# A change to a kernel

A Trainium2 kernel in raw Bass. Each change is traced through the code before it is run; then its result is given, and at the end why.

## The inputs

From the reference program:

~~~python
kernel_name = 'mk_decoder_preln_d2_seqx_r4_7cac3d'
~~~

The reference program's inputs, by name, type and shape:

~~~text
x: float32 [2, 1024, 256]
ctx_1024: float32 [2, 77, 256]
fside_BxSxS2_0: float32 [2, 1024, 77]
L0_attn_in_proj_w: float32 [1024, 256]
L0_attn_conv_w: float32 [512, 1, 4]
L0_attn_conv_b: float32 [512]
L0_attn_x_proj_w: float32 [48, 512]
L0_attn_dt_proj_w: float32 [512, 16]
L0_attn_dt_proj_b: float32 [512]
L0_attn_A_log: float32 [512, 16]
L0_attn_D: float32 [512]
L0_attn_out_proj_w: float32 [256, 512]
L0_xattn_Wq: float32 [256, 256]
L0_xattn_bq: float32 [256]
L0_xattn_Wk: float32 [256, 256]
L0_xattn_bk: float32 [256]
L0_xattn_Wv: float32 [256, 256]
L0_xattn_bv: float32 [256]
L0_xattn_Wo: float32 [256, 256]
L0_xattn_bo: float32 [256]
L0_xattn_distance_scaling: float32 []
L0_ffn_wg: float32 [256, 8]
L0_ffn_w1: float32 [8, 256, 1024]
L0_ffn_w2: float32 [8, 1024, 256]
L1_attn_ln1_g: float32 [256]
L1_attn_ln1_b: float32 [256]
L1_attn_ln2_g: float32 [256]
L1_attn_ln2_b: float32 [256]
L1_attn_ln3_g: float32 [256]
L1_attn_ln3_b: float32 [256]
L1_attn_w_pot: float32 [256, 2]
L1_attn_b_pot: float32 [2]
L1_attn_w_bk: float32 [2, 256]
L1_attn_b_bk: float32 [256]
L1_attn_w_qkv: float32 [256, 1536]
L1_attn_b_qkv: float32 [1536]
L1_attn_w_out: float32 [512, 256]
L1_attn_b_out: float32 [256]
L1_attn_w_ff1: float32 [256, 1024]
L1_attn_b_ff1: float32 [1024]
L1_attn_w_ff2: float32 [1024, 256]
L1_attn_b_ff2: float32 [256]
L1_xattn_Wq: float32 [256, 256]
L1_xattn_bq: float32 [256]
L1_xattn_Wk: float32 [256, 256]
L1_xattn_bk: float32 [256]
L1_xattn_Wv: float32 [256, 256]
L1_xattn_bv: float32 [256]
L1_xattn_Wo: float32 [256, 256]
L1_xattn_bo: float32 [256]
L1_ffn_gate_w: float32 [8, 256]
L1_ffn_w1: float32 [8, 1024, 256]
L1_ffn_w2: float32 [8, 256, 1024]
L1_ffn_w3: float32 [8, 1024, 256]
~~~

## The kernel

This version passes the check below. Parts that the changes do not touch are left out, as marked.

~~~python
from contextlib import ExitStack
import concourse.bass as bass
from concourse import mybir
from concourse.bass import ds
ALU = mybir.AluOpType
ACT = mybir.ActivationFunctionType
F32 = mybir.dt.float32
BF16 = mybir.dt.bfloat16
F32R = mybir.dt.float32r
U32 = mybir.dt.uint32
AX_X = mybir.AxisListType.X
P = 128
B, S, D = 2, 1024, 256
T = B * S
NT = T // P
TB = S // P
KD = D // P
# ... lines 18 to 20 left out
        self.eng, self.sem, self.n, self.base, self.k = eng, sem, 0, None, 0
# ... lines 22 to 36 left out
        self.base, self.k, self.per = i * per + self.n, 0, per
    def leave(self, trips):
        assert self.k == self.per, (self.k, self.per)
        self.base, self.n = None, self.n + trips * self.per
class LayerNorm:
    def __init__(self, g, ctx, name, src, dst, dstT, banks, gain=None, bias=None, split=None, stats=None, arrived=None):
        nc = g.nc
        self.g, self.src, self.dst, self.dstT, self.banks = g, src, dst, dstT, banks
        self.gain, self.bias, self.split = gain, bias, split
        sem = g.semaphores(name + "_")
        self.chain, self.var_ready, self.std_ready = sem("chain"), sem("var_ready"), sem("std_ready")
        self.xn_ready, self.tp_ready, self.xt_ready = sem("xn_ready"), sem("tp_ready"), sem("xt_ready")
        self.hi_ready, self.lo_ready = sem("hi_ready"), sem("lo_ready")
        if split:
            self.hi, self.lo = split
        sb = lambda n, s: ctx.enter_context(nc.sbuf_tensor(f"{name}_{n}", s, F32))
# ... lines 53 to 59 left out
        ch = Chain(dve, self.chain)
# ... lines 61 to 80 left out
    def dve_low(self, dve, t):
        dve.wait_ge(self.hi_ready, t + 1)
        n = slice(t * P, (t + 1) * P)
        dve.tensor_tensor(self.lo[:, :, n], self.bank_view(t), self.hi[:, :, n].bitcast(F32), ALU.subtract).then_inc(self.lo_ready, 1)
    def bank_view(self, t):
        return self.banks[t % len(self.banks)][:, 0:D].rearrange("p (k n) -> p k n", k=KD)
    def act(self, act):
        self.act_std(act)
        self.act_transposed(act)
    def act_std(self, act):
        act.wait_ge(self.var_ready, 1)
        act.activation(self.std[:, :], self.mv[:, :, 1], ACT.Sqrt, bias=self.g.eps[:, 0:1]).then_inc(self.std_ready, 1)
    def act_transposed(self, act):
# ... lines 94 to 121 stand in the diff
    return pe.matmul(out, al, bh, start=False, stop=last)
class G:
    def __init__(self, nc):
        self.nc, self.made = nc, []
# ... lines 126 to 139 left out
def same_place(nc, name, shape, dtype):
    with nc.sbuf_tensor(name, shape, dtype) as t:
        return t
def setup(g, ctx, a):
    nc = g.nc
    sb = lambda n, s, dt=F32: ctx.enter_context(nc.sbuf_tensor(n, s, dt))
    g.X = sb("X", [P, NT, D])
    g.XTr = same_place(nc, "XTr", [P, KD, T], F32R)
    g.XT = sb("XT", [P, KD, T])
    g.ident = sb("ident", [P, P])
    g.upper = sb("upper", [P, P])
    g.ones = sb("ones", [P, P])
# ... lines 152 to 154 left out
    g.PS = [g.ps[:, i, :] for i in range(8)]
    const_chain = g.semaphores("s_")("const_chain")
    g.x_loaded = [nc.alloc_semaphore(name=f"x_loaded{j}") for j in range(NT // 4)]
    with nc.Block() as block:
# ... lines 159 to 163 left out
        def _(pool):
# ... lines 165 to 170 left out
            ch.add(pool.affine_select(out=g.ident[:, :], in_=g.ident[:, :], compare_op=ALU.not_equal, fill=1.0,
                                      base=0, pattern=[[-1, P]], channel_multiplier=1))
            ch(pool.affine_select(out=g.upper[:, :], in_=g.ones[:, :], compare_op=ALU.is_ge, fill=0.0,
                                  base=0, pattern=[[1, P]], channel_multiplier=-1))
DI, NS, DC, R = 512, 16, 4, 16
# ... lines 176 to 179 left out
TC = W // P
NU = NS * CI
UR, HR, YR, AR, CR = 2, 8, 8, 6, 2
LAG = 5
# ... lines 184 to 187 left out
def mamba(g, a):
    nc = g.nc
    PS = g.PS
    with ExitStack() as ctx:
        sb = lambda n, s, dt=F32: ctx.enter_context(nc.sbuf_tensor(n, s, dt))
        sem = g.semaphores("m_")
# ... lines 194 to 202 left out
        XN = sb("m_XN", [P, TC, D])
# ... lines 204 to 211 left out
        BT = sb("BT", [P, 2, TC, NS])
        ZT = sb("ZT", [P, TC, DI])
        GD = sb("GD", [P, TC, CI, P])
        CB = sb("CB", [P, CR, 4, W])
# ... lines 216 to 224 left out
        rstd_ready, xn_ready = sem("rstd_ready"), sem("xn_ready")
        ones_ready, diag_ready, na_ready = sem("ones_ready"), sem("diag_ready"), sem("na_ready")
        xt_full, xt_ready = sem("xt_full"), sem("xt_ready")
# ... lines 228 to 230 left out
        xp_full, xp_ready, bt_full, bt_ready = sem("xp_full"), sem("xp_ready"), sem("bt_full"), sem("bt_ready")
# ... lines 232 to 724 left out
NH, HD, SK = 16, 16, 77
HALF = NH // 2
HW = HALF * SK
NCH = -(-HW // P)
# ... lines 729 to 733 left out
def attention(g, a, pre, sparse):
    nc = g.nc
    ps, PS = g.ps, g.PS
    with ExitStack() as ctx:
        sb = lambda n, s, dt=F32: ctx.enter_context(nc.sbuf_tensor(pre + n, s, dt))
        sem = g.semaphores(pre)
# ... lines 740 to 752 left out
        zeros = sb("zeros", [P, NCH * P])
        if sparse:
            SC = sb("SC", [P, NT, NH, SK])
# ... lines 756 to 766 left out
        else:
            LB = sb("LB", [P, NT, SK])
            scaling = sb("scaling", [P, 2])
            SC = sb("SC", [P, 2, NH, SK])
# ... lines 771 to 773 left out
        VD = nc.dram_tensor(pre + "values", (B, 2, NCH * P * P), F32).ap()
        loaded, hm, vz = sem("loaded"), sem("hm"), sem("vz")
        ln = LayerNorm(g, ctx, pre + "ln", g.X, XN, g.XT, PS[0:4], stats=g.x_stats)
# ... lines 777 to 796 left out
        with nc.Block() as block:
# ... lines 798 to 1025 left out
            def _(dve):
# ... lines 1027 to 1038 left out
                if sparse:
# ... lines 1040 to 1045 left out
                    def thresholds(half):
                        n = NT * NH // 2
                        R = slice(half * n, (half + 1) * n)
# ... lines 1049 to 1097 left out
                def add_out(i):
                    row = g.X[:, ds(i, 1), :].rearrange("p a (c n) -> p (a c) n", n=P)
# ... lines 1100 to 1162 left out
E = 8
F = 1024
FC = F // P
CAP = T // E
CB = CAP // P
NTE = NT * E
BIG = float(1 << 20)
class Router:
    def __init__(self, g, ctx, pre):
        nc = g.nc
        self.g = g
        sb = lambda n, s, dt=F32: ctx.enter_context(nc.sbuf_tensor(pre + "r_" + n, s, dt))
        sem = g.semaphores(pre + "r_")
        self.sb = sb
        self.wg = sb("wg", [P, KD, E])
        self.L, self.EX, self.A1, self.A2 = (sb(n, [P, NT, E]) for n in ("L", "EX", "A1", "A2"))
        self.TOT, self.CUM, self.first = (sb(n, [P, E, NT]) for n in ("TOT", "CUM", "first"))
        self.OH = sb("OH", [P, NT, E])
        self.PL = sb("PL", [P, NT, E])
        self.e8 = sb("e8", [P, E])
        self.logits_ready, self.exp_in, self.exp_out = sem("logits_ready"), sem("exp_in"), sem("exp_out")
        self.oh_ready, self.count_ready, self.const = sem("oh_ready"), sem("count_ready"), sem("const")
    def pool(self, pool):
        pool.iota(self.e8[:, :], pattern=[[1, E]], base=-E, channel_multiplier=0,
                  allow_small_or_imprecise_dtypes=True).then_inc(self.const, 1)
        pool.memset(self.first[:, :, :], 1.0).then_inc(self.const, 1)
        pool.wait_ge(self.const, 2)
# ... lines 1190 to 1200 stand in the diff
        pe.matmul(self.g.PS[5][:, 0:NTE], self.g.upper[:, :], oh, start=True, stop=True)
        pe.matmul(self.g.PS[6][:, 0:NTE], self.g.ones[:, :], oh, start=True, stop=True).then_inc(self.count_ready, 1)
    def wide(self, x):
        return x.unsqueeze(2).to_broadcast([P, NT, E])
    def row(self, x):
        return x.unsqueeze(1).to_broadcast([P, NT, E])
    def dve_first(self, dve, ch, best, onehot, low):
        ch(dve.tensor_tensor(self.A1[:, :, :], best, self.row(self.e8[:, :]), ALU.mult))
        ch(dve.tensor_reduce(low, self.A1[:, :, :], AX_X, ALU.min))
        ch(dve.tensor_tensor(onehot, self.row(self.e8[:, :]), self.wide(low), ALU.is_equal))
    def dve_places(self, dve, ch):
        dve.sem_inc(self.oh_ready, 1)
        dve.wait_ge(self.count_ready, 1)
        dve.wait_ge(self.const, 3)
        flat = lambda x: x[:, :, :].rearrange("p e t -> p (e t)")
        ch(dve.tensor_copy(self.TOT[:, :, :], self.g.PS[6][:, 0:NTE].rearrange("p (t e) -> p e t", e=E)))
        ch(dve.tensor_tensor_scan(flat(self.CUM), flat(self.first), flat(self.TOT), 0.0, ALU.mult, ALU.add))
        ch(dve.tensor_tensor(self.TOT[:, :, :], self.CUM[:, :, :], self.TOT[:, :, :], ALU.subtract))
        ch(dve.tensor_tensor(self.PL[:, :, :], self.g.PS[5][:, 0:NTE].rearrange("p (t e) -> p t e", e=E),
                             self.TOT[:, :, :].rearrange("p e t -> p t e"), ALU.add))
        ch(dve.tensor_scalar(self.PL[:, :, :], self.PL[:, :, :], 1.0, None, ALU.subtract))
def ffn0(g, a):
    nc, PS = g.nc, g.PS
    with ExitStack() as ctx:
        sb = lambda n, s, dt=F32: ctx.enter_context(nc.sbuf_tensor("f0_" + n, s, dt))
        sem = g.semaphores("f0_")
        WR = 2
        w1, w2 = sb("w1", [P, WR, KD, F]), sb("w2", [P, WR, FC, D])
        XN = sb("XN", [P, NT, D])
        rt = Router(g, ctx, "f0_")
        gate, low, loc, slot, keep, gk, t1 = (sb(n, [P, NT]) for n in ("gate", "low", "loc", "slot", "keep", "gk", "t1"))
        put, get = sb("put", [P, NT], U32), sb("get", [P, NT], U32)
        zeros = sb("zeros", [P, 2 * D])
        DI = sb("DI", [P, 2, CB, D])
        DIT = sb("DIT", [P, 2, 2, KD, CAP], F32R)
# ... lines 1236 to 1238 left out
        EO = sb("EO", [P, 2, CB, D])
        rows_in = nc.dram_tensor("f0_rows_in", (E * CAP, D), F32).ap()
        rows_out = nc.dram_tensor("f0_rows_out", (E * CAP, D), F32).ap()
        ln = LayerNorm(g, ctx, "f0_ln", g.X, XN, g.XT, PS[0:4], stats=g.x_stats)
        chain, wg_loaded = sem("chain"), sem("wg_loaded")
        w_loaded = [sem(f"w_loaded{i}") for i in range(WR)]
        zeroed, cleared = sem("zeroed"), sem("cleared")
        slots_ready, scattered = sem("slots_ready"), sem("scattered")
        di_loaded = [sem(f"di_loaded{i}") for i in range(2)]
        dtp_ready, dit_ready = sem("dtp_ready"), sem("dit_ready")
        h_ready, ht_ready, eo_ready, eo_copied = sem("h_ready"), sem("ht_ready"), sem("eo_ready"), sem("eo_copied")
        stored = [sem(f"stored{i}") for i in range(2)]
        gathered = [sem(f"gathered{i}") for i in range(NT // 4)]
        wh_ready, wl_ready, ditl_ready, hth_ready = sem("wh_ready"), sem("wl_ready"), sem("ditl_ready"), sem("hth_ready")
        added = sem("added")
        with nc.Block() as block:
# ... lines 1255 to 1372 left out
            def _(dve):
# ... lines 1374 to 1377 left out
                lg = PS[4][:, 0:NTE].rearrange("p (t e) -> p t e", e=E)
# ... lines 1379 to 1396 left out
                for e in range(E):
                    for s in range(CB):
                        dve.wait_ge(dit_ready, CB * e + s + 1)
                        rows = slice(s * P, (s + 1) * P)
                        dve.tensor_tensor(DIT[:, 1, e % 2, :, rows], PS[s][:, 0:D].rearrange("p (k n) -> p k n", k=KD),
                                          DIT[:, 0, e % 2, :, rows].bitcast(F32), ALU.subtract).then_inc(ditl_ready, 1)
# ... lines 1403 to 1406 left out
                for t in range(NT):
                    if t % 4 == 0:
                        dve.wait_ge(gathered[t // 4], 16 * 4)
                    dve.scalar_tensor_tensor(g.X[:, t, :], XN[:, t, :], gk[:, t:t + 1], g.X[:, t, :], ALU.mult, ALU.add).then_inc(added, 1)
                    g.keep_stats(dve, g.stats, g.X, added, t)
# ... lines 1412 to 1417 stand in the diff
    with ExitStack() as ctx:
        sb = lambda n, s, dt=F32: ctx.enter_context(nc.sbuf_tensor("f1_" + n, s, dt))
        sem = g.semaphores("f1_")
        WSZ = 2 * KD * F + FC * D
        PART = WSZ // 3
        W = sb("W", [P, 4 * WSZ], F32R)
# ... lines 1424 to 1453 stand in the diff
        stored = [sem(f"stored{i}") for i in range(2)]
        gathered = [sem(f"gathered{i}") for i in range(NT // 4)]
        hi_ready, lo_ready, ditl_ready, htl_ready = sem("hi_ready"), sem("lo_ready"), sem("ditl_ready"), sem("htl_ready")
        added, room_free, out_stored = sem("added"), sem("room_free"), sem("out_stored")
        WPARTS = ("f1_w1", "f1_w3", "f1_w2")
        def high_part(p):
            at = (p // 3 % 2) * 2 * WSZ + p % 3 * PART
            return W[:, at:at + PART]
        def low_part(p):
            at = (p // 3 % 2) * 2 * WSZ + WSZ + p % 3 * PART
            return W[:, at:at + PART]
        with nc.Block() as block:
            @block.sync
            def _(sp):
                sp.dma_start(rt.wg[:, :, :], a["f1_wg"]).then_inc(wg_loaded, 16)
# ... lines 1469 to 1493 stand in the diff
                sp.wait_ge(out_stored, 16 * (NT // 4))
            @block.gpsimd
            def _(pool):
# ... lines 1497 to 1502 stand in the diff
                        pool.dma_start(stage[:, p % 3, :], a[WPARTS[p % 3]][p // 3]).then_inc(w_loaded[p % 3], 16)
                def split(e):
                    for q in range(3):
                        p = 3 * e + q
                        hi, lo = high_part(p), low_part(p)
                        if e == 2:
                            pool.wait_ge(w_first[q], 16 * 3)
                        else:
                            pool.wait_ge(w_loaded[q], 16 * (e - 2))
                        pool.tensor_tensor(hi, stage[:, q, :], zeros[:, 0:1].to_broadcast([P, PART]), ALU.add).then_inc(hi_ready, 1)
                        pool.wait_ge(hi_ready, p + 1)
                        pool.tensor_tensor(lo, stage[:, q, :], hi.bitcast(F32), ALU.subtract).then_inc(lo_ready, 1)
# ... lines 1515 to 1527 stand in the diff
                    pool.wait_ge(eo_ready, last + 1)
# ... lines 1529 to 1554 stand in the diff
                    room = pe.value_load(tabi[0:1, 1, k:k + 1], min_val=0, max_val=2 * WSZ)
                    pe.wait_ge(lo_ready, ex * 3 + 2)
                    pe.wait_ge(ditl_ready, k + 1)
                    for w, ready, used in ((0, h1_ready, sg_ready), (1, h3_ready, hh_ready)):
                        if k >= 1:
                            pe.wait_ge(used, k)
                        for hf in range(2):
                            for kd in range(KD):
                                at = room + (w * KD * F + kd * F + hf * 512)
                                ins = products(pe, PS[2 * w + hf][:, :], DIT[:, 0, k % 2, kd, :], DIT[:, 1, k % 2, kd, :],
# ... lines 1565 to 1587 left out
                pe.sem_inc(eo_ready, 1)
                take_rows(0)
                for k in range(MB + 1):
                    if k >= 1:
                        turn(k - 1)
                    if k + 1 < MB:
                        take_rows(k + 1)
                    if k < MB:
                        now = up(k)
                    if k >= 1:
                        down(k - 1, *before)
# ... lines 1599 to 1618 stand in the diff
                            act.wait_ge(htp_ready, 2 * (k - 1) + hf + 1)
                            act.activation(HT[:, 0, (k - 1) % 2, 4 * hf:4 * hf + 4, :], PS[7 if hf else 4][:, :].rearrange("p (c n) -> p c n", c=4),
                                           ACT.Copy).then_inc(ht_ready, 1)
                    if k + 1 < MB:
                        rows(k + 1)
                    if k < MB:
                        act.wait_ge(h1_ready, k + 1)
# ... lines 1626 to 1654 stand in the diff
                    if banned is not None:
                        ch(dve.tensor_tensor(v3(rt.A1), v3(MK), banned, ALU.mult))
                        ch(dve.tensor_tensor(v3(MK), v3(MK), v3(rt.A1), ALU.subtract))
                    dve.wait_ge(rt.exp_out, q + 1)
# ... lines 1659 to 1707 stand in the diff
                            dve.wait_ge(ht_ready, 2 * (k - 1) + hf + 1)
                            dve.tensor_tensor(HT[:, 1, (k - 1) % 2, 4 * hf:4 * hf + 4, :], PS[7 if hf else 4][:, :].rearrange("p (c n) -> p c n", c=4),
                                              HT[:, 0, (k - 1) % 2, 4 * hf:4 * hf + 4, :].bitcast(F32), ALU.subtract).then_inc(htl_ready, 1)
                    if k + 1 < MB:
                        rows_lo(k + 1)
                    if k < MB:
                        dve.wait_ge(sg_ready, k + 1)
# ... lines 1715 to 1722 stand in the diff
                                dve.wait_ge(added, 8 * j + t % 4 + 1)
                            dve.scalar_tensor_tensor(g.X[:, t, :], GR[:, t, q, :], m[:, t:t + 1], g.X[:, t, :], ALU.mult,
                                                     ALU.add).then_inc(added, 1)
CL = 32
NC = S // CL
PAIRS, HDW = 4, 64
ETA, DT_STEP, FLOOR = 0.1, 0.01, 0.1
GS = 8
NG = CL // GS
def mixer1(g, a):
    nc = g.nc
    with ExitStack() as ctx:
        Hrow = ctx.enter_context(nc.sbuf_tensor("Hrow", [P, NT, D], F32))
        x = Scratch(nc)
        XN = ctx.enter_context(nc.sbuf_tensor("h_XN", [P, NT, D], F32))
        w = MixerWeights(g, ctx)
        POT = same_place(nc, "r_POT", [2, T], F32)
        lo = ctx.enter_context(nc.sbuf_tensor("mix_lo", [P, KD, T], F32R))
# ... lines 1741 to 1747 left out
        sb = lambda n, s, dt=F32: ctx.enter_context(g.nc.sbuf_tensor("mix_" + n, s, dt))
# ... lines 1749 to 1769 left out
    for dst, name in names:
# ... lines 1771 to 1780 left out
            self.sp = sb("sp", [P, 5, CL + NT])
# ... lines 1782 to 1795 left out
def mixer_core(g, a, Hrow, XN, x, POT, w, halves):
    nc, PS, ps = g.nc, g.PS, g.ps
    NP = PAIRS
    NQ = 2 * PAIRS * P
    with ExitStack() as ctx:
        sb = lambda n, s, dt=F32: ctx.enter_context(nc.sbuf_tensor("h_" + n, s, dt))
        sem = g.semaphores("h_")
# ... lines 1803 to 1807 left out
        GR = sb("GR", [3, T])
# ... lines 1809 to 1825 left out
        hi, lo = halves
        CH, Dn, DD, nDi, sp, CT, tm, mx, rc = x.CH, x.Dn, x.DD, x.nDi, x.sp, x.CT, x.tm, x.mx, x.rc
# ... lines 1828 to 1833 left out
        xn_ready, tp_ready, xt_ready = sem("xn_ready"), sem("tp_ready"), sem("xt_ready")
        bp_ready, bp_added, pot_scaled, pot_ready, pot_copied = (
            sem(n) for n in ("bp_ready", "bp_added", "pot_scaled", "pot_ready", "pot_copied"))
# ... lines 1837 to 1854 left out
        xr_ready, xr_turned, hi_ready, lo_ready = sem("xr_ready"), sem("xr_turned"), sem("hi_ready"), sem("lo_ready")
# ... lines 1856 to 1904 left out
                def low_first(k):
                    pool.wait_ge(uh_ready, KD)
                    for c in range(2):
                        n = slice(c * 512, (c + 1) * 512)
                        pool.tensor_tensor(w.l1[:, k, n], w.w1[:, k, n], w.h1[:, k, n].bitcast(F32), ALU.subtract).then_inc(ul_ready, 1)
# ... lines 1910 to 2483 left out
    nc, PS = g.nc, g.PS
    with ExitStack() as ctx:
        sb = lambda n, s, dt=F32: ctx.enter_context(nc.sbuf_tensor("g_" + n, s, dt))
        sem = g.semaphores("g_")
        bf1, bf2, h1, l1, h2, l2 = w.bf1, w.bf2, w.h1, w.l1, w.h2, w.l2
        hi, lo = halves
# ... lines 2490 to 2561 left out
def build(nc, a, out, which=range(6)):
    g = G(nc)
    g.out = out
    with ExitStack() as ctx:
        setup(g, ctx, a)
        g.end_stage()
        for stage in [STAGES[w] for w in which]:
# ... lines 2569 to 2572 left out
        with nc.semaphore("stored") as stored, nc.Block() as block:
# ... lines 2574 to 2639 left out
    rows = r.results[0]["out_rows"]
    return np.ascontiguousarray(rows.transpose(1, 0, 2)).reshape(B, S, D)
~~~

## The check

Each version is built for the chip and then run in the instruction-level simulator with its race detector on. The run must end, and the outputs must be finite and agree with the reference within bounds. A version can fail by a data race, a semaphore race, a deadlock, NaN or inf, wrong values, a read of memory that it has not written, or a refusal by the build. The simulator fills memory that was never written with NaN and refuses most reads of bytes that still belong to an earlier tile.

## Change 1, to the kernel above

~~~diff
--- before.py
+++ after.py
@@ -94,28 +94,32 @@
         if self.dstT is None and not self.split:
             return
         for t in range(NT):
-            act.wait_ge(self.tp_ready, t + 1)
-            bank = self.banks[t % len(self.banks)]
-            if self.split:
-                act.activation(self.hi[:, :, t * P:(t + 1) * P], self.bank_view(t), ACT.Copy).then_inc(self.hi_ready, 1)
-                continue
-            if self.gain is None:
-                act.activation(self.dstT[:, :, t * P:(t + 1) * P],
-                               bank[:, 0:D].rearrange("p (k n) -> p k n", k=KD), ACT.Copy).then_inc(self.xt_ready, 1)
-            else:
-                for k in range(KD):
-                    ins = act.activation(self.dstT[:, k, t * P:(t + 1) * P], bank[:, k * P:(k + 1) * P], ACT.Identity,
-                                         bias=self.bias[:, k:k + 1], scale=self.gain[:, k:k + 1])
-                ins.then_inc(self.xt_ready, 1)
+            self.act_tile(act, t)
+    def act_tile(self, act, t):
+        act.wait_ge(self.tp_ready, t + 1)
+        bank = self.banks[t % len(self.banks)]
+        if self.split:
+            act.activation(self.hi[:, :, t * P:(t + 1) * P], self.bank_view(t), ACT.Copy).then_inc(self.hi_ready, 1)
+            return
+        if self.gain is None:
+            act.activation(self.dstT[:, :, t * P:(t + 1) * P],
+                           bank[:, 0:D].rearrange("p (k n) -> p k n", k=KD), ACT.Copy).then_inc(self.xt_ready, 1)
+        else:
+            for k in range(KD):
+                ins = act.activation(self.dstT[:, k, t * P:(t + 1) * P], bank[:, k * P:(k + 1) * P], ACT.Identity,
+                                     bias=self.bias[:, k:k + 1], scale=self.gain[:, k:k + 1])
+            ins.then_inc(self.xt_ready, 1)
     def pe(self, pe):
         for t in range(NT):
-            pe.wait_ge(self.xn_ready, t + 1)
-            if t >= len(self.banks):
-                pe.wait_ge(self.lo_ready if self.split else self.xt_ready, t + 1 - len(self.banks))
-            bank = self.banks[t % len(self.banks)]
-            for k in range(KD):
-                ins = pe.transpose(bank[:, k * P:(k + 1) * P], self.dst[:, t, k * P:(k + 1) * P], self.g.ident[:, :])
-            ins.then_inc(self.tp_ready, 1)
+            self.pe_tile(pe, t)
+    def pe_tile(self, pe, t):
+        pe.wait_ge(self.xn_ready, t + 1)
+        if t >= len(self.banks):
+            pe.wait_ge(self.lo_ready if self.split else self.xt_ready, t + 1 - len(self.banks))
+        bank = self.banks[t % len(self.banks)]
+        for k in range(KD):
+            ins = pe.transpose(bank[:, k * P:(k + 1) * P], self.dst[:, t, k * P:(k + 1) * P], self.g.ident[:, :])
+        ins.then_inc(self.tp_ready, 1)
 def products(pe, out, ah, al, bh, bl, first, last):
     pe.matmul(out, ah, bh, start=first, stop=False)
     pe.matmul(out, ah, bl, start=False, stop=False)
@@ -1190,11 +1194,14 @@
         pool.memset(self.first[:, :, 0:1], 0.0).then_inc(self.const, 1)
     def pe_logits(self, pe, ln):
         for t in range(NT):
-            pe.wait_ge(ln.xt_ready, t + 1)
-            for kd in range(KD):
-                ins = pe.matmul(self.g.PS[4][:, t * E:(t + 1) * E], self.g.XT[:, kd, t * P:(t + 1) * P], self.wg[:, kd, :],
-                                start=(kd == 0), stop=(kd == KD - 1))
-        ins.then_inc(self.logits_ready, 1)
+            self.pe_logits_tile(pe, ln, t)
+    def pe_logits_tile(self, pe, ln, t):
+        pe.wait_ge(ln.xt_ready, t + 1)
+        for kd in range(KD):
+            ins = pe.matmul(self.g.PS[4][:, t * E:(t + 1) * E], self.g.XT[:, kd, t * P:(t + 1) * P], self.wg[:, kd, :],
+                            start=(kd == 0), stop=(kd == KD - 1))
+        if t == NT - 1:
+            ins.then_inc(self.logits_ready, 1)
     def pe_counts(self, pe):
         pe.wait_ge(self.oh_ready, 1)
         oh = self.OH[:, :, :].rearrange("p t e -> p (t e)")
@@ -1412,6 +1419,7 @@
                 g.keep_stats(dve, g.stats, g.X, added, NT)
     g.x_stats = g.stats
 MB = 2 * T // P + E - 1
+KEPT = 16
 def ffn1(g, a):
     nc, PS = g.nc, g.PS
     I32 = mybir.dt.int32
@@ -1424,30 +1432,45 @@
         stage = sb("stage", [P, 3, PART])
         XN = sb("XN", [P, NT, D])
         rt = Router(g, ctx, "f1_")
-        OH1, OH2, AB, MK = (sb(n, [P, NT, E]) for n in ("OH1", "OH2", "AB", "MK"))
+        OH1, OH2, AB, MK, LG = (sb(n, [P, NT, E]) for n in ("OH1", "OH2", "AB", "MK", "LG"))
         m1, m2, low, mult1, mult2, t1 = (sb(n, [P, NT]) for n in ("m1", "m2", "low", "mult1", "mult2", "t1"))
-        idx = [sb(f"idx{i}", [P, NT], U32) for i in range(2)]
+        SL, BK, LW = (sb(n, [P, 2, NT]) for n in ("SL", "BK", "LW"))
+        SLI = sb("SLI", [P, 2, NT], I32)
+        lane, tile_no, pair_no = sb("lane", [P, P]), sb("tile_no", [P, NT]), sb("pair_no", [P, 2])
+        slot_id, unused = sb("slot_id", [P, MB]), sb("unused", [P, MB])
+        slot_row = sb("slot_row", [P, MB], I32)
+        slot_out = sb("slot_out", [P, MB], U32)
         nb, start, ends = (sb(n, [P, E]) for n in ("nb", "start", "ends"))
         nbi = sb("nbi", [P, E], I32)
         blk = sb("blk", [P, MB])
         cmp = sb("cmp", [P, MB, E])
         tab = sb("tab", [P, 3, MB + 1])
         tabi = sb("tabi", [P, 3, MB + 1], I32)
-        zeros = sb("zeros", [P, 3 * D])
-        DI = sb("DI", [P, 3, D])
+        zeros = sb("zeros", [P, 2])
+        DI = sb("DI", [P, 4, D])
+        kept = g.XT[:, :, :].rearrange("p k n -> p (k n)").rearrange("p (b d) -> p b d", d=D)
         DIT = sb("DIT", [P, 2, 2, KD, P], F32R)
+        onehots = same_place(nc, "f1_onehots", [P, 2, NT, P + 3 * MB], BF16)
+        AH, EQ, BH = onehots[:, :, :, 0:P], onehots[:, :, :, P:P + MB], onehots[:, :, :, P + MB:P + 3 * MB]
         HT = sb("HT", [P, 2, 2, FC, P], F32R)
         SG, HH = (XN[:, 8 * q:8 * q + 8, :].rearrange("p t d -> p (t d)").rearrange("p (u f) -> p u f", f=F) for q in range(2))
         EO = sb("EO", [P, 2, D])
         GR = W[:, 0:2 * NT * D].bitcast(F32).rearrange("p (t q d) -> p t q d", q=2, d=D)
         rows_in = nc.dram_tensor("f1_rows_in", (MB * P, D), F32).ap()
         rows_out = nc.dram_tensor("f1_rows_out", (MB * P, D), F32).ap()
+        xn_rows = nc.dram_tensor("f1_xn_rows", (T + 1, D), F32).ap()
+        y_rows = nc.dram_tensor("f1_y_rows", (2 * T + 1 + MB * P, D), F32).ap()
         ln = LayerNorm(g, ctx, "f1_ln", g.X, XN, g.XT, PS[0:4], stats=g.x_stats)
         chain, wg_loaded = sem("chain"), sem("wg_loaded")
         w_first, w_loaded = ([sem(f"{n}{i}") for i in range(3)] for n in ("w_first", "w_loaded"))
-        zeroed, cleared, consts = sem("zeroed"), sem("cleared"), sem("consts")
-        slots_ready, scattered = sem("slots_ready"), sem("scattered")
-        di_loaded = [sem(f"di_loaded{i}") for i in range(3)]
+        zeroed, xn_stored, consts = sem("zeroed"), sem("xn_stored"), sem("consts")
+        slots_ready, eq_ready, ah_ready = sem("slots_ready"), sem("eq_ready"), sem("ah_ready")
+        bt_ready, bp_ready = sem("bt_ready"), sem("bp_ready")
+        ids_summed, ids_ready, scattered = sem("ids_summed"), sem("ids_ready"), sem("scattered")
+        first_in = [sem(f"first_in{i}") for i in range(KEPT)]
+        spill_in, spill_out, fetched = ([sem(f"{n}{i}") for i in range(4)] for n in ("spill_in", "spill_out", "fetched"))
+        slot_free = [sem(f"slot_free{i}") for i in range(MB - 2 - 2 * KEPT)]
+        di_loaded = [sem(f"di_loaded{i}") for i in range(4)]
         dtp_ready, dit_ready = sem("dtp_ready"), sem("dit_ready")
         h1_ready, h3_ready, sg_ready, hh_ready = sem("h1_ready"), sem("h3_ready"), sem("sg_ready"), sem("hh_ready")
         htp_ready, ht_ready, eo_ready, eo_copied = sem("htp_ready"), sem("ht_ready"), sem("eo_ready"), sem("eo_copied")
@@ -1469,25 +1492,38 @@
                 for q in range(3):
                     sp.dma_start(stage[:, q, :], a[WPARTS[q]][0]).then_inc(w_first[q], 16)
                 sp.wait_ge(zeroed, 1)
-                for q in range(MB // 3):
-                    sp.dma_start(rows_in[q * 3 * P:(q + 1) * 3 * P, :].rearrange("(p r) d -> p (r d)", r=3),
-                                 zeros[:, :]).then_inc(cleared, 16)
+                sp.dma_start(xn_rows[0:1, :].rearrange("a (p c) -> (a p) c", c=2), zeros[:, :]).then_inc(xn_stored, 16)
+                for j in range(NT // 4):
+                    sp.wait_ge(ln.xn_ready, 4 * (j + 1))
+                    sp.dma_start(xn_rows[1 + 4 * j * P:1 + 4 * (j + 1) * P, :].rearrange("(t p) d -> p t d", p=P),
+                                 XN[:, 4 * j:4 * j + 4, :]).then_inc(xn_stored, 16)
                 for p in range(3, 9):
                     sp.wait_ge(lo_ready, p - 2)
                     sp.dma_start(stage[:, p % 3, :], a[WPARTS[p % 3]][p // 3]).then_inc(w_first[p % 3], 16)
-                sp.wait_ge(scattered, 16 * 2 * NT)
+                for n in range(MB - KEPT):
+                    k = KEPT + n
+                    sp.wait_ge(spill_in[n % 4], 16 * (n // 4 + 1))
+                    sp.dma_start(rows_in[k * P:(k + 1) * P, :], DI[:, n % 4, :]).then_inc(spill_out[n % 4], 16)
                 LAG = 4
-                for k in range(MB + LAG):
+                for n in range(MB - KEPT + LAG):
+                    k = KEPT + n
                     if k < MB:
-                        if k >= 3:
-                            sp.wait_ge(dtp_ready, k - 2)
-                        sp.dma_start(DI[:, k % 3, :], rows_in[k * P:(k + 1) * P, :]).then_inc(di_loaded[k % 3], 16)
-                    if k >= LAG:
-                        o = k - LAG
+                        if n >= 4:
+                            sp.wait_ge(dtp_ready, k - 3)
+                        else:
+                            sp.wait_ge(spill_out[n], 16 * ((MB - KEPT + 3 - n) // 4))
+                        sp.dma_start(DI[:, n % 4, :], rows_in[k * P:(k + 1) * P, :]).then_inc(di_loaded[n % 4], 16)
+                    o = k - LAG
+                    if KEPT <= o < MB - 2:
                         sp.wait_ge(eo_copied, o + 1)
                         sp.dma_start(rows_out[o * P:(o + 1) * P, :], EO[:, o % 2, :]).then_inc(stored[o % 2], 16)
-                for n in range(2):
-                    sp.wait_ge(stored[n], 16 * ((MB + 1 - n) // 2))
+                for free in slot_free:
+                    sp.wait_ge(free, 16)
+                sp.wait_ge(scattered, 16 * (MB - len(slot_free)))
+                for j in range(NT // 4):
+                    sp.dma_start(GR[:, 4 * j:4 * j + 4, :, :],
+                                 y_rows[1 + 8 * j * P:1 + 8 * (j + 1) * P, :].rearrange("(t p q) d -> p t q d", p=P, q=2)).then_inc(
+                        gathered[j], 16)
                 for j in range(NT // 4):
                     sp.wait_ge(added, 8 * (j + 1))
                     sp.dma_start(g.out[:, 4 * j:4 * j + 4, :], g.X[:, 4 * j:4 * j + 4, :]).then_inc(out_stored, 16)
@@ -1497,6 +1533,14 @@
                 pool.memset(zeros[:, :], 0.0).then_inc(zeroed, 1)
                 rt.pool(pool)
                 pool.iota(blk[:, :], pattern=[[1, MB]], base=0, channel_multiplier=0,
+                          allow_small_or_imprecise_dtypes=True).then_inc(consts, 1)
+                pool.iota(unused[:, :], pattern=[[P, MB]], base=2 * T + 1, channel_multiplier=1,
+                          allow_small_or_imprecise_dtypes=True).then_inc(consts, 1)
+                pool.iota(lane[:, :], pattern=[[1, P]], base=0, channel_multiplier=0,
+                          allow_small_or_imprecise_dtypes=True).then_inc(consts, 1)
+                pool.iota(tile_no[:, :], pattern=[[1, NT]], base=0, channel_multiplier=0,
+                          allow_small_or_imprecise_dtypes=True).then_inc(consts, 1)
+                pool.iota(pair_no[:, :], pattern=[[1, 2]], base=1, channel_multiplier=2,
                           allow_small_or_imprecise_dtypes=True).then_inc(consts, 1)
                 def load(p):
                     if p < 3 * E:
@@ -1515,13 +1559,16 @@
                         pool.wait_ge(lo_ready, p + 1)
                         load(p + 3)
                 pool.wait_ge(zeroed, 1)
+                pool.wait_ge(xn_stored, 16 * (1 + NT // 4))
+                pool.wait_ge(ids_ready, 1)
+                for k in range(MB):
+                    n = k - KEPT
+                    if n >= 4:
+                        pool.wait_ge(spill_out[n % 4], 16 * (n // 4))
+                    pool.indirect_dma_start(out=kept[:, k, :] if n < 0 else DI[:, n % 4, :], out_offset=None, in_=xn_rows,
+                                            in_offset=bass.IndirectOffsetOnAxis(ap=slot_row[:, k:k + 1].bitcast(U32), axis=0),
+                                            bounds_check=T, oob_is_err=False).then_inc(first_in[k] if n < 0 else spill_in[n % 4], 16)
                 pool.wait_ge(slots_ready, 1)
-                pool.wait_ge(cleared, 16 * (MB // 3))
-                for t in range(NT):
-                    for q in range(2):
-                        pool.indirect_dma_start(out=rows_in, out_offset=bass.IndirectOffsetOnAxis(ap=idx[q][:, t:t + 1], axis=0),
-                                                in_=XN[:, t, :], in_offset=None, bounds_check=MB * P - 1,
-                                                oob_is_err=False).then_inc(scattered, 16)
                 pool.wait_ge(lo_ready, 6)
                 for e in range(2, E):
                     last = pool.value_load(tabi[0:1, 2, e - 2:e - 1], min_val=0, max_val=MB)
@@ -1529,26 +1576,60 @@
                     pool.sem_inc(room_free, 1)
                     pool.wait_ge(room_free, e - 1)
                     split(e)
-                pool.wait_ge(eo_ready, MB + 1)
-                for n in range(2):
-                    pool.wait_ge(stored[n], 16 * ((MB + 1 - n) // 2))
-                for t in range(NT):
-                    for q in range(2):
-                        pool.indirect_dma_start(out=GR[:, t, q, :], out_offset=None, in_=rows_out,
-                                                in_offset=bass.IndirectOffsetOnAxis(ap=idx[q][:, t:t + 1], axis=0),
-                                                bounds_check=MB * P - 1, oob_is_err=False).then_inc(gathered[t // 4], 16)
+                def scatter(k, rows, done):
+                    pool.indirect_dma_start(out=y_rows, out_offset=bass.IndirectOffsetOnAxis(ap=slot_out[:, k:k + 1], axis=0),
+                                            in_=rows, in_offset=None, bounds_check=2 * T + MB * P, oob_is_err=False).then_inc(done, 16)
+                def fetch_back(n):
+                    if n == 0:
+                        pool.wait_ge(scattered, 16 * KEPT)
+                    if n >= KEPT:
+                        pool.wait_ge(slot_free[n - KEPT], 16)
+                    pool.wait_ge(stored[n % 2], 16 * (n // 2 + 1))
+                    pool.dma_start(kept[:, n % KEPT, :], rows_out[(KEPT + n) * P:(KEPT + n + 1) * P, :]).then_inc(fetched[n % 4], 16)
+                for k in range(KEPT):
+                    pool.wait_ge(eo_copied, k + 1)
+                    scatter(k, kept[:, k, :], scattered)
+                last = MB - 2 - KEPT
+                for i in range(last + 2):
+                    if i < last:
+                        fetch_back(i)
+                    n = i - 2
+                    if n >= 0:
+                        pool.wait_ge(fetched[n % 4], 16 * (n // 4 + 1))
+                        scatter(KEPT + n, kept[:, n % KEPT, :], slot_free[n] if n < len(slot_free) else scattered)
+                for k in range(MB - 2, MB):
+                    pool.wait_ge(eo_copied, k + 1)
+                    scatter(k, EO[:, k % 2, :], scattered)
             @block.tensor
             def _(pe):
-                ln.pe(pe)
-                pe.wait_ge(wg_loaded, 16)
-                rt.pe_logits(pe, ln)
+                for t in range(NT + 2):
+                    if t < NT:
+                        ln.pe_tile(pe, t)
+                    if t == 2:
+                        pe.wait_ge(wg_loaded, 16)
+                    if t >= 2:
+                        rt.pe_logits_tile(pe, ln, t - 2)
                 rt.pe_counts(pe)
+                for q in range(2):
+                    pe.wait_ge(bt_ready, q + 1)
+                    pe.wait_ge(bp_ready, q + 1)
+                    for t in range(NT):
+                        if t % 8 == 0:
+                            pe.wait_ge(ah_ready, 2 * q + t // 8 + 1)
+                        ins = pe.matmul(PS[7][:, 0:2 * MB], AH[:, q, t, :], BH[:, q, t, :], start=(q == 0 and t == 0),
+                                        stop=(q == 1 and t == NT - 1))
+                ins.then_inc(ids_summed, 1)
                 def take_rows(k):
-                    pe.wait_ge(di_loaded[k % 3], 16 * (k // 3 + 1))
+                    n = k - KEPT
+                    if n < 0:
+                        pe.wait_ge(first_in[k], 16)
+                    else:
+                        pe.wait_ge(di_loaded[n % 4], 16 * (n // 4 + 1))
+                    rows = kept[:, k, :] if n < 0 else DI[:, n % 4, :]
                     if k >= 1:
                         pe.wait_ge(ditl_ready, k)
                     for kd in range(KD):
-                        ins = pe.transpose(PS[6][:, kd * P:(kd + 1) * P], DI[:, k % 3, kd * P:(kd + 1) * P], g.ident[:, :])
+                        ins = pe.transpose(PS[6][:, kd * P:(kd + 1) * P], rows[:, kd * P:(kd + 1) * P], g.ident[:, :])
                     ins.then_inc(dtp_ready, 1)
                 def up(k):
                     ex = pe.value_load(tabi[0:1, 0, k:k + 1], min_val=0, max_val=E - 1)
@@ -1599,20 +1680,24 @@
                     before = now
             @block.scalar
             def _(act):
-                def split_high(e):
-                    for q in range(3):
-                        act.wait_ge(w_first[q], 16 * (e + 1))
-                        act.activation(high_part(3 * e + q), stage[:, q, :], ACT.Copy).then_inc(hi_ready, 1)
-                ln.act(act)
-                split_high(0)
+                def split_high(e, q):
+                    act.wait_ge(w_first[q], 16 * (e + 1))
+                    act.activation(high_part(3 * e + q), stage[:, q, :], ACT.Copy).then_inc(hi_ready, 1)
+                ln.act_std(act)
+                for t in range(NT):
+                    ln.act_tile(act, t)
+                    if t in (7, 11, 15):
+                        split_high(0, (7, 11, 15).index(t))
+                act.wait_ge(consts, 5)
                 for q in range(2):
-                    act.wait_ge(rt.exp_in, q + 1)
-                    act.activation(rt.EX[:, :, :], rt.L[:, :, :], ACT.Exp).then_inc(rt.exp_out, 1)
-                split_high(1)
+                    act.wait_ge(eq_ready, q + 1)
+                    act.activation(BH[:, q, :, MB:2 * MB], EQ[:, q, :, :], ACT.Copy, scale=pair_no[:, q:q + 1]).then_inc(bp_ready, 1)
                 def rows(k):
                     act.wait_ge(dtp_ready, k + 1)
                     act.activation(DIT[:, 0, k % 2, :, :], PS[6][:, 0:D].rearrange("p (k n) -> p k n", k=KD), ACT.Copy).then_inc(dit_ready, 1)
                 rows(0)
+                for q in range(3):
+                    split_high(1, q)
                 for k in range(MB + 1):
                     if k >= 1:
                         for hf in range(2):
@@ -1626,29 +1711,96 @@
                         act.activation(SG[:, k % 2, :].rearrange("p (h f) -> p h f", h=2), g.ps[:, 0:2, :], ACT.Silu).then_inc(sg_ready, 1)
                     if k >= 1:
                         act.wait_ge(eo_ready, k + 1)
-                        if k >= 3:
-                            act.wait_ge(stored[(k - 1) % 2], 16 * ((k - 1) // 2))
-                        act.activation(EO[:, (k - 1) % 2, :], PS[5][:, 0:D], ACT.Copy).then_inc(eo_copied, 1)
+                        n = k - 1 - KEPT
+                        if n >= 2:
+                            act.wait_ge(stored[n % 2], 16 * (n // 2))
+                        act.activation(kept[:, k - 1, :] if n < 0 else EO[:, n % 2, :], PS[5][:, 0:D], ACT.Copy).then_inc(eo_copied, 1)
+                    if k in (1, 2):
+                        act.wait_ge(rt.exp_in, k)
+                        act.activation(rt.EX[:, :, :], rt.L[:, :, :], ACT.Exp).then_inc(rt.exp_out, 1)
             @block.vector
             def _(dve):
                 ch = Chain(dve, chain)
                 ln.dve(dve)
+                def low_first(p):
+                    dve.wait_ge(hi_ready, p + 1)
+                    dve.tensor_tensor(low_part(p), stage[:, p % 3, :], high_part(p).bitcast(F32), ALU.subtract).then_inc(lo_ready, 1)
+                low_first(0)
+                low_first(1)
                 dve.wait_ge(rt.const, 3)
                 dve.wait_ge(rt.logits_ready, 1)
                 v3 = lambda x: x[:, :, :]
                 lg = PS[4][:, 0:NTE].rearrange("p (t e) -> p t e", e=E)
-                ch(dve.tensor_copy(v3(rt.PL), lg))
-                ch(dve.tensor_scalar(v3(AB), v3(rt.PL), -1.0, None, ALU.mult))
-                ch(dve.tensor_tensor(v3(AB), v3(AB), v3(rt.PL), ALU.max))
-                ch(dve.tensor_reduce(m1[:, :], v3(rt.PL), AX_X, ALU.max))
+                ch(dve.tensor_copy(v3(LG), lg))
+                ch(dve.tensor_reduce(m1[:, :], v3(LG), AX_X, ALU.max))
+                ch(dve.tensor_tensor(v3(rt.A2), v3(LG), rt.wide(m1[:, :]), ALU.is_equal))
+                rt.dve_first(dve, ch, v3(rt.A2), v3(OH1), low[:, :])
+                ch(dve.scalar_tensor_tensor(v3(rt.A2), v3(OH1), -3.0e38, v3(LG), ALU.mult, ALU.add))
+                ch(dve.tensor_reduce(m2[:, :], v3(rt.A2), AX_X, ALU.max))
+                ch(dve.tensor_tensor(v3(rt.A2), v3(rt.A2), rt.wide(m2[:, :]), ALU.is_equal))
+                rt.dve_first(dve, ch, v3(rt.A2), v3(OH2), low[:, :])
+                ch(dve.tensor_tensor(v3(rt.OH), v3(OH1), v3(OH2), ALU.add))
+                rt.dve_places(dve, ch)
+                ch(dve.tensor_scalar(nbi[:, :], rt.CUM[:, :, NT - 1], float(P - 1), None, ALU.add))
+                ch(dve.tensor_scalar(nbi[:, :], nbi[:, :], 7, None, ALU.arith_shift_right))
+                ch(dve.tensor_copy(nb[:, :], nbi[:, :]))
+                ch(dve.tensor_tensor_scan(ends[:, :], g.ones[:, 0:E], nb[:, :], 0.0, ALU.mult, ALU.add))
+                ch(dve.tensor_tensor(start[:, :], ends[:, :], nb[:, :], ALU.subtract))
+                ch(dve.scalar_tensor_tensor(v3(rt.PL), rt.row(start[:, :]), float(P), v3(rt.PL), ALU.mult, ALU.add))
+                for q, oh in enumerate((OH1, OH2)):
+                    ch(dve.tensor_tensor(v3(rt.A1), v3(rt.PL), v3(oh), ALU.mult))
+                    ch(dve.tensor_reduce(SL[:, q, :], v3(rt.A1), AX_X, ALU.add))
+                ch(dve.tensor_copy(v3(SLI), v3(SL)))
+                ch(dve.tensor_scalar(v3(SLI), v3(SLI), 7, None, ALU.arith_shift_right))
+                ch(dve.tensor_copy(v3(BK), v3(SLI)))
+                ch(dve.scalar_tensor_tensor(v3(LW), v3(BK), -float(P), v3(SL), ALU.mult, ALU.add))
+                dve.wait_ge(consts, 5)
+                for q in range(2):
+                    dve.tensor_tensor(EQ[:, q, :, :], blk[:, :].unsqueeze(1).to_broadcast([P, NT, MB]),
+                                      BK[:, q, :].unsqueeze(2).to_broadcast([P, NT, MB]), ALU.is_equal).then_inc(eq_ready, 1)
+                    dve.wait_ge(eq_ready, q + 1)
+                    dve.tensor_tensor(BH[:, q, :, 0:MB], EQ[:, q, :, :],
+                                      tile_no[:, :].unsqueeze(2).to_broadcast([P, NT, MB]), ALU.mult).then_inc(bt_ready, 1)
+                    for hf in range(2):
+                        ts = slice(8 * hf, 8 * hf + 8)
+                        dve.tensor_tensor(AH[:, q, ts, :], lane[:, :].unsqueeze(1).to_broadcast([P, 8, P]),
+                                          LW[:, q, ts].unsqueeze(2).to_broadcast([P, 8, P]), ALU.is_equal).then_inc(ah_ready, 1)
+                ch(dve.tensor_tensor(cmp[:, :, :], blk[:, :].unsqueeze(2).to_broadcast([P, MB, E]),
+                                     ends[:, :].unsqueeze(1).to_broadcast([P, MB, E]), ALU.is_ge))
+                ch(dve.memset(tab[:, :, :], 0.0))
+                ch(dve.tensor_reduce(tab[:, 0, 0:MB], cmp[:, :, :], AX_X, ALU.add))
+                dve.wait_ge(ids_summed, 1)
+                ch(dve.tensor_copy(slot_id[:, :], PS[7][:, MB:2 * MB]))
+                ch(dve.scalar_tensor_tensor(slot_id[:, :], PS[7][:, 0:MB], float(2 * P), slot_id[:, :], ALU.mult, ALU.add))
+                ch(dve.tensor_scalar(slot_row[:, :], slot_id[:, :], 1.0, None, ALU.add))
+                ch(dve.tensor_scalar(slot_row[:, :], slot_row[:, :], 1, None, ALU.arith_shift_right))
+                dve.sem_inc(ids_ready, 1)
+                ch(dve.scalar_tensor_tensor(unused[:, :], slot_id[:, :], 0.0, unused[:, :], ALU.is_equal, ALU.mult))
+                ch(dve.tensor_tensor(slot_out[:, :], slot_id[:, :], unused[:, :], ALU.add))
+                ch(dve.tensor_scalar(tab[:, 0, 0:MB], tab[:, 0, 0:MB], float(E - 1), None, ALU.min))
+                ch(dve.tensor_copy(tabi[:, 0, :], tab[:, 0, :]))
+                ch(dve.tensor_scalar(tabi[:, 1, :], tabi[:, 0, :], 1, None, ALU.bitwise_and))
+                ch(dve.tensor_copy(tab[:, 1, :], tabi[:, 1, :]))
+                ch(dve.tensor_scalar(tab[:, 1, :], tab[:, 1, :], float(2 * WSZ), None, ALU.mult))
+                ch(dve.tensor_copy(tab[:, 2, 0:E], ends[:, :]))
+                ch(dve.tensor_copy(tabi[:, 1:3, :], tab[:, 1:3, :]))
+                dve.sem_inc(slots_ready, 1)
+                low_first(2)
+                def rows_lo(k):
+                    dve.wait_ge(dit_ready, k + 1)
+                    dve.tensor_tensor(DIT[:, 1, k % 2, :, :], PS[6][:, 0:D].rearrange("p (k n) -> p k n", k=KD),
+                                      DIT[:, 0, k % 2, :, :].bitcast(F32), ALU.subtract).then_inc(ditl_ready, 1)
+                rows_lo(0)
+                for p in range(3, 6):
+                    low_first(p)
                 def weight(m, banned, out, q):
                     ch(dve.tensor_tensor(v3(rt.A2), v3(AB), rt.wide(m), ALU.max))
                     if q:
-                        ch(dve.tensor_tensor(v3(rt.L), v3(rt.PL), rt.wide(m), ALU.subtract))
+                        ch(dve.tensor_tensor(v3(rt.L), v3(LG), rt.wide(m), ALU.subtract))
                         ch(dve.tensor_scalar(v3(rt.L), v3(rt.L), 0.0, None, ALU.min))
                         dve.sem_inc(rt.exp_in, 1)
                     else:
-                        dve.tensor_tensor(v3(rt.L), v3(rt.PL), rt.wide(m), ALU.subtract).then_inc(rt.exp_in, 1)
+                        dve.tensor_tensor(v3(rt.L), v3(LG), rt.wide(m), ALU.subtract).then_inc(rt.exp_in, 1)
                         dve.wait_ge(rt.exp_in, 1)
                     ch(dve.scalar_tensor_tensor(v3(rt.A1), v3(rt.A2), 0.02, v3(rt.L), ALU.mult, ALU.add))
                     ch(dve.tensor_scalar(v3(MK), v3(rt.A1), 0.0, None, ALU.is_ge))
@@ -1659,49 +1811,6 @@
                     ch(dve.tensor_tensor(v3(rt.A1), v3(rt.EX), v3(MK), ALU.mult))
                     ch(dve.tensor_reduce(t1[:, :], v3(rt.A1), AX_X, ALU.add))
                     ch(dve.reciprocal(out, t1[:, :]))
-                weight(m1[:, :], None, mult1[:, :], 0)
-                ch(dve.tensor_tensor(v3(rt.A2), v3(rt.PL), rt.wide(m1[:, :]), ALU.is_equal))
-                rt.dve_first(dve, ch, v3(rt.A2), v3(OH1), low[:, :])
-                ch(dve.tensor_scalar(v3(rt.A2), v3(OH1), -3.0e38, None, ALU.mult))
-                ch(dve.tensor_tensor(v3(rt.A2), v3(rt.PL), v3(rt.A2), ALU.add))
-                ch(dve.tensor_reduce(m2[:, :], v3(rt.A2), AX_X, ALU.max))
-                ch(dve.tensor_tensor(v3(rt.A2), v3(rt.A2), rt.wide(m2[:, :]), ALU.is_equal))
-                rt.dve_first(dve, ch, v3(rt.A2), v3(OH2), low[:, :])
-                weight(m2[:, :], v3(OH1), mult2[:, :], 1)
-                ch(dve.tensor_tensor(v3(rt.OH), v3(OH1), v3(OH2), ALU.add))
-                rt.dve_places(dve, ch)
-                ch(dve.tensor_scalar(nbi[:, :], rt.CUM[:, :, NT - 1], float(P - 1), None, ALU.add))
-                ch(dve.tensor_scalar(nbi[:, :], nbi[:, :], 7, None, ALU.arith_shift_right))
-                ch(dve.tensor_copy(nb[:, :], nbi[:, :]))
-                ch(dve.tensor_tensor_scan(ends[:, :], g.ones[:, 0:E], nb[:, :], 0.0, ALU.mult, ALU.add))
-                ch(dve.tensor_tensor(start[:, :], ends[:, :], nb[:, :], ALU.subtract))
-                ch(dve.tensor_scalar(start[:, :], start[:, :], float(P), None, ALU.mult))
-                ch(dve.tensor_tensor(v3(rt.PL), v3(rt.PL), rt.row(start[:, :]), ALU.add))
-                for q, oh in enumerate((OH1, OH2)):
-                    ch(dve.tensor_tensor(v3(rt.A1), v3(rt.PL), v3(oh), ALU.mult))
-                    ch(dve.tensor_reduce(t1[:, :], v3(rt.A1), AX_X, ALU.add))
-                    ch(dve.tensor_copy(idx[q][:, :], t1[:, :]))
-                dve.wait_ge(consts, 1)
-                ch(dve.tensor_tensor(cmp[:, :, :], blk[:, :].unsqueeze(2).to_broadcast([P, MB, E]),
-                                     ends[:, :].unsqueeze(1).to_broadcast([P, MB, E]), ALU.is_ge))
-                ch(dve.memset(tab[:, :, :], 0.0))
-                ch(dve.tensor_reduce(tab[:, 0, 0:MB], cmp[:, :, :], AX_X, ALU.add))
-                ch(dve.tensor_scalar(tab[:, 0, 0:MB], tab[:, 0, 0:MB], float(E - 1), None, ALU.min))
-                ch(dve.tensor_copy(tabi[:, 0, :], tab[:, 0, :]))
-                ch(dve.tensor_scalar(tabi[:, 1, :], tabi[:, 0, :], 1, None, ALU.bitwise_and))
-                ch(dve.tensor_copy(tab[:, 1, :], tabi[:, 1, :]))
-                ch(dve.tensor_scalar(tab[:, 1, :], tab[:, 1, :], float(2 * WSZ), None, ALU.mult))
-                ch(dve.tensor_copy(tab[:, 2, 0:E], ends[:, :]))
-                ch(dve.tensor_copy(tabi[:, 1:3, :], tab[:, 1:3, :]))
-                dve.sem_inc(slots_ready, 1)
-                for p in range(6):
-                    dve.wait_ge(hi_ready, p + 1)
-                    dve.tensor_tensor(low_part(p), stage[:, p % 3, :], high_part(p).bitcast(F32), ALU.subtract).then_inc(lo_ready, 1)
-                def rows_lo(k):
-                    dve.wait_ge(dit_ready, k + 1)
-                    dve.tensor_tensor(DIT[:, 1, k % 2, :, :], PS[6][:, 0:D].rearrange("p (k n) -> p k n", k=KD),
-                                      DIT[:, 0, k % 2, :, :].bitcast(F32), ALU.subtract).then_inc(ditl_ready, 1)
-                rows_lo(0)
                 for k in range(MB + 1):
                     if k >= 1:
                         for hf in range(2):
@@ -1715,8 +1824,14 @@
                         dve.wait_ge(h3_ready, k + 1)
                         dve.tensor_tensor(HH[:, k % 2, :].rearrange("p (h f) -> p h f", h=2), SG[:, k % 2, :].rearrange("p (h f) -> p h f", h=2),
                                           g.ps[:, 2:4, :], ALU.mult).then_inc(hh_ready, 1)
+                    if k == 1:
+                        ch(dve.tensor_scalar(v3(AB), v3(LG), -1.0, None, ALU.mult))
+                        ch(dve.tensor_tensor(v3(AB), v3(AB), v3(LG), ALU.max))
+                        weight(m1[:, :], None, mult1[:, :], 0)
+                    if k == 2:
+                        weight(m2[:, :], v3(OH1), mult2[:, :], 1)
                 for j in range(NT // 4):
-                    dve.wait_ge(gathered[j], 16 * 8)
+                    dve.wait_ge(gathered[j], 16)
                     for q, m in enumerate((mult1, mult2)):
                         for t in range(4 * j, 4 * j + 4):
                             if q:
~~~

### Trace

1. Hunks in order.
- LayerNorm `act_tile`/`pe_tile` and Router `pe_logits_tile`: loop bodies become methods.
- Allocations: `LG`, `SL`, `BK`, `LW`, `SLI`, iota tables, slot tables; `DI` goes 3 to 4 slots; `kept` views `g.XT`; bf16 `onehots` sits in the place of `HT`; DRAM `xn_rows`, `y_rows`; many semaphores.
- SP: XN rows stored, 23 blocks spilled and reloaded, `GR` loaded plainly.
- Pool: five iotas, gathers by slot, scatters by slot.
- PE: logits interleaved with transposes, one-hot matmuls into PS[7].
- ACT: `split_high` interleaved, `bp_ready`, EO into `kept`, Exp at k = 1, 2.
- DVE: routing reordered, slot tables, weights at k = 1, 2.

2. Constants. T=2048, NT=16, MB=32+7=39, KEPT=16. `slot_free` has 39-2-32=5 entries. XT is 2·2048 floats, or 16 blocks of 256, so `kept` has exactly 16 slots.

3. LayerNorm and logits. PE at t=4 waits xt_ready 1, and logits tile t-2 waits xt_ready t-1. ACT raises xt_ready tile by tile. ACT stops at t=7 for `w_first[0]`, whose DMA SP issues at its start. The logits bank PS[4] is outside `PS[0:4]`, and each tile's two matmuls are adjacent. `logits_ready` fires at t=15.

4. Are the one-hot bytes safe under `HT`? The one-hots take 2·16·245·2 = 15680 bytes, HT 16384. The first HT write waits `htp_ready`, raised by PE after its 32 one-hot matmuls. `BH` halves are disjoint: DVE writes 0:MB, ACT writes MB:2MB. ACT waits eq_ready q+1, and DVE waits the same count before reading EQ. PE waits bt, bp and ah (2q+t//8+1 gives 1, 2, 3, 4). Every byte read is written.

5. Values in bf16. tile_no is at most 15. pair_no[p,q] = 1+2p+q, at most 256, exact in bf16. At most one token hits each (lane, block), so the PSUM sum has at most a single term. The output row is lane, the column is block. The group starts at q=0, t=0 only, in PS[7], which nothing else uses until `turn`. A `[P,1]` scale and SBUF operands are legal for an ACTIVATE as the Trainium skill describes it. Each DVE instruction has one PSUM input at most.

6. Slot numbers. slot_id = 256t+2p+1+q = 2·token+1+q. (id+1)>>1 = token+1 for both q; empty slots give 0, the zero row. `xn_rows` has T+1 rows, bounds T. Unused slots go to 4097+128k+p, at most 2T+39·128, equal to the bounds check. GR row 1+256t+2p+q is the same formula. Every token has two places, so rows 1..4096 are all written, each by one index.

7. Is `tabi` written when PE loads it? Gathers start on `ids_ready`, before the `tabi` writes. But `take_rows(1)` precedes `up(0)` and waits ditl_ready 1, which comes from `rows_lo(0)`, after `dve.sem_inc(slots_ready, 1)` on DVE. That edge orders it. Pool reads `slot_out` and `tabi` after slots_ready.

8. Startup deadlock? SP p=5 waits lo_ready 3, from `low_first(2)` after slots_ready, which needs only hi_ready 3. SP p=6 needs lo 4: `low_first(3)` after `rows_lo(0)`, which needs dtp 1, first_in[0], then pool. Pool needs xn_stored 80, issued by SP before the p loop, and ids_ready. ACT `split_high(1,q)` follows `rows(0)` and needs w_first 32, SP p=3..5. No cycle. Pool gather n=4 waits spill_out, which SP reaches after lo 6; lo 6 does not need pool further.

9. Spill counts. Slot 0 carries n=0,4,..,20, six; the wait (26-n)//4 gives 6,6,6,5, matching slots 0 to 3. Gather n=4 waits spill_out[0] 16. Reload n=4 (k=20) waits dtp_ready 17, meaning take_rows(16) has read slot 0. di_loaded n//4+1 agrees. Each semaphore has one DMA in flight.

10. EO stores. o runs 16..36, 21 stores. ACT n=2 waits stored[0] 16; n=21 waits stored[1] 160, from n=1..19, ten; n=22 waits 176, eleven even ones. Rows 37, 38 remain in EO and are scattered directly. SP at k waits eo_copied for k-4, reachable with loads through k-1 issued.

11. Scatter and fetch. Sixteen scatters bring `scattered` to 256 before the first fetch. n=16..20 wait slot_free 0..4. Later scatters: n=5..20 is 16, plus 2, so 34 = 39-5, SP's count. Fetch n+4 is issued after scatter n waited fetched[n%4]. GR overlies W; SP's wait covers the last eo_copied, hence all PE reads and pool splits.

12. `kept` as both input and output: gathers follow the logits through ids_ready; ACT overwrites slot r after eo_ready, later than take_rows(r). XN becomes SG after xn_stored is waited by pool, whose gather leads to PE and then ACT. Ordered.

13. Exp placement. At k=1 DVE does htl, `rows_lo(2)` and hh before waiting exp_out 1; ACT needs eo_ready 2, from down(0), whose up(1) needs hh_ready 1 and ditl 2. All are already given. At k=2 the needs are hh_ready 2 and ditl 3, given at k=1. EX is rewritten only after exp_in 2, past the first reads. `LG`, `OH1`, `m1` and `m2` remain intact.

14. lo_ready/hi_ready: ACT and DVE give six each, and pool starts after lo 6. `consts` gets five increments for waits of 5.

15. Space. Growth: 512-128+384+128+512+64+8+624-3064+1024 = 64 bytes, somewhat above with padding to 32 (about 128). Printed tensors: X, XT, XN 49152; ident, upper, ones 1536; W 98304; stage 24576; DIT 4096; HT 16384; EO 2048; DI 4096; sum 200192. Router and small tables bring about 212128 bytes, against about 208 KiB. LayerNorm scratch, eps and stats are left out and would take a few hundred more. The total cannot be closed, but the old version stood about 100 bytes lower and fitted.

16. Weighing. No race, cycle or wrong index appeared. The riskiest access is PE's `value_load` of `tabi`; `pe.wait_ge(ditl_ready, k)` in `take_rows(1)` orders it. The residual doubt is SBUF space and the hidden lines. The forecast is that the version passes.

Verdict before the run: it passes the check (chance of passing: 77 in 100).

### Result

The version passed the check.

## Why change 1 passed

A near version failed with a data race:

~~~text
RaceCondition: Single-core race (core 0)
WRITE(f1_y_rows) without proper synchronization with prior op WRITE(f1_y_rows) that updates f1_scattered to 144, but this WRITE only waited on f1_scattered >= 0 since its last clear or decrement (225 increments before that are not counted). Both are SDMA packets (numbered per (queue, engine) ring, over the whole run, in the order their producers registered them): prior is packets on SWDGE queue 0 (qPoolDynamic) engines 0,1,2,3,4,5,6,7,8,9,10,11,12,13,14,15 (#94 on engine 0); current is packets on SWDGE queue 0 (qPoolDynamic) engines 1,2,3,4,5,6,7,8,9,10,11,12,13,14,15 (#97 on engine 0): the tw [cut]
[cut]
~~~

From that version to this one (the hunks that bear on the fault; one other is left out):

~~~diff
--- before.py
+++ after.py
@@ -1438,5 +1438,5 @@
         SLI = sb("SLI", [P, 2, NT], I32)
         lane, tile_no, pair_no = sb("lane", [P, P]), sb("tile_no", [P, NT]), sb("pair_no", [P, 2])
-        slot_id = sb("slot_id", [P, MB])
+        slot_id, unused = sb("slot_id", [P, MB]), sb("unused", [P, MB])
         slot_row = sb("slot_row", [P, MB], I32)
         slot_out = sb("slot_out", [P, MB], U32)
@@ -1460,5 +1460,5 @@
         rows_out = nc.dram_tensor("f1_rows_out", (MB * P, D), F32).ap()
         xn_rows = nc.dram_tensor("f1_xn_rows", (T + 1, D), F32).ap()
-        y_rows = nc.dram_tensor("f1_y_rows", (2 * T + 1, D), F32).ap()
+        y_rows = nc.dram_tensor("f1_y_rows", (2 * T + 1 + MB * P, D), F32).ap()
         ln = LayerNorm(g, ctx, "f1_ln", g.X, XN, g.XT, PS[0:4], stats=g.x_stats)
         chain, wg_loaded = sem("chain"), sem("wg_loaded")
@@ -1535,4 +1535,6 @@
                 pool.iota(blk[:, :], pattern=[[1, MB]], base=0, channel_multiplier=0,
                           allow_small_or_imprecise_dtypes=True).then_inc(consts, 1)
+                pool.iota(unused[:, :], pattern=[[P, MB]], base=2 * T + 1, channel_multiplier=1,
+                          allow_small_or_imprecise_dtypes=True).then_inc(consts, 1)
                 pool.iota(lane[:, :], pattern=[[1, P]], base=0, channel_multiplier=0,
                           allow_small_or_imprecise_dtypes=True).then_inc(consts, 1)
@@ -1577,5 +1579,5 @@
                 def scatter(k, rows, done):
                     pool.indirect_dma_start(out=y_rows, out_offset=bass.IndirectOffsetOnAxis(ap=slot_out[:, k:k + 1], axis=0),
-                                            in_=rows, in_offset=None, bounds_check=2 * T, oob_is_err=False).then_inc(done, 16)
+                                            in_=rows, in_offset=None, bounds_check=2 * T + MB * P, oob_is_err=False).then_inc(done, 16)
                 def fetch_back(n):
                     if n == 0:
@@ -1753,5 +1755,5 @@
                 ch(dve.tensor_copy(v3(BK), v3(SLI)))
                 ch(dve.scalar_tensor_tensor(v3(LW), v3(BK), -float(P), v3(SL), ALU.mult, ALU.add))
-                dve.wait_ge(consts, 4)
+                dve.wait_ge(consts, 5)
                 for q in range(2):
                     dve.tensor_tensor(EQ[:, q, :, :], blk[:, :].unsqueeze(1).to_broadcast([P, NT, MB]),
@@ -1773,5 +1775,7 @@
                 ch(dve.tensor_scalar(slot_row[:, :], slot_id[:, :], 1.0, None, ALU.add))
                 ch(dve.tensor_scalar(slot_row[:, :], slot_row[:, :], 1, None, ALU.arith_shift_right))
-                dve.tensor_copy(slot_out[:, :], slot_id[:, :]).then_inc(ids_ready, 1)
+                dve.sem_inc(ids_ready, 1)
+                ch(dve.scalar_tensor_tensor(unused[:, :], slot_id[:, :], 0.0, unused[:, :], ALU.is_equal, ALU.mult))
+                ch(dve.tensor_tensor(slot_out[:, :], slot_id[:, :], unused[:, :], ALU.add))
                 ch(dve.tensor_scalar(tab[:, 0, 0:MB], tab[:, 0, 0:MB], float(E - 1), None, ALU.min))
                 ch(dve.tensor_copy(tabi[:, 0, :], tab[:, 0, :]))
~~~

The easiest place to break is the scatter: the first sixteen scatters share `scattered`, and no wait separates the completion of one from the next. They are safe only if no two name the same row of `y_rows`. The 39 blocks have 4992 slots for 4096 token places, so 896 slots are empty, each with `slot_id` 0.

The near version copied `slot_id` straight into `slot_out`, so every empty slot wrote row 0. Its message reports two SWDGE writes of `f1_y_rows`. The prior one takes `f1_scattered` to 144, the ninth increment of 16, and the current one waited only on `f1_scattered >= 0`. The shared bytes are likely row 0, since the message is cut.

Here `ALU.is_equal, ALU.mult` keeps `unused` only where the id is 0, and `slot_out` adds it to the id. Empty slots get 4097+128k+p, at most 9088, which is also `bounds_check`. Used slots get 1 to 4096. All rows differ. `slots_ready` follows both writes.

The rule comes from the message, and the Trainium skill's DMA page supports it: nothing orders DMAs across engines, and indices within one scatter must be unique. `GR` starts at row 1, so the near version's clash touched only unread bytes (chip effect not run).

The trace in hindsight. The forecast was right. Step 6 decided it: "Unused slots go to 4097+128k+p" and "each by one index" give the distinct rows, with the bound recounted as 9088. It did not say why distinctness matters: that the scatters run unordered was never raised. Step 16 named `value_load` of `tabi` as the riskiest access instead, a real edge that is closed as step 7 says.

The counts 15680, 34 scatters, 21 stores, 200192 and 212128 (with 32-byte padding) hold.

Step 15 rested on left-out allocations, and the successful build settles that space doubt. Step 5's claim that nothing else uses PS[7] until `turn` rested on left-out lines; the run reported no conflict there.

To carry over. When a change makes several indirect scatters into one DRAM tensor without waits between them, check that every index up to `bounds_check`, those of padding slots included, is unique across all of them, and that `bounds_check` meets the tensor's size.
